# A change to a kernel

A Trainium2 kernel in Tile. Each change is traced through the code before it is run; then its result is given, and at the end why.

## The kernel

This version passes the check below. Parts that the changes do not touch are left out, as marked.

~~~python
from contextlib import ExitStack
import numpy as np
import concourse.bacc as bacc
import concourse.bass as bass
import concourse.tile as tile
from concourse import mybir
from concourse._compat import with_exitstack
from concourse.bass_utils import run_bass_kernel_spmd
from concourse.masks import make_identity
F32 = mybir.dt.float32
I32 = mybir.dt.int32
BF16 = mybir.dt.bfloat16
AF = mybir.ActivationFunctionType
ALU = mybir.AluOpType
AX = mybir.AxisListType
P = 128
B, S, D = 16, 128, 256
NH = 16
NG, GT = 4, 512
ENGINES = {mybir.EngineType.PE, mybir.EngineType.Activation, mybir.EngineType.DVE, mybir.EngineType.Pool}
HUGE = 2.0 ** 100
SENT = -1.0e30
FOUND = 1.0e30
WSLOT = 4352
# ... lines 25 to 29 left out
def flamingo_gated(ctx: ExitStack, tc: tile.TileContext, a, out):
    nc = tc.nc
    const = ctx.enter_context(tc.tile_pool(name="const", bufs=1))
    resid = ctx.enter_context(tc.tile_pool(name="resid", bufs=1))
    xtp = ctx.enter_context(tc.tile_pool(name="xtp", bufs=4))
    wp = ctx.enter_context(tc.tile_pool(name="wp", bufs=4))
    small = ctx.enter_context(tc.tile_pool(name="small", bufs=6))
    row = ctx.enter_context(tc.tile_pool(name="row", bufs=4))
    psum = ctx.enter_context(tc.tile_pool(name="psum", bufs=8, space=bass.MemoryType.PSUM))
    def bank(name):
        return psum.tile([P, 512], F32, tag="ps", name=name)
    def broadcast(ap, n):
        return ap.rearrange("(o n) -> o n", o=1).to_broadcast([P, n])
    xb = [resid.tile([P, D], F32, tag=f"x{b}", name=f"x{b}") for b in range(B)]
    def load_x(b):
        nc.sync.dma_start(out=xb[b], in_=a["x"][b])
    for b in range(2):
        load_x(b)
    gates = const.tile([P, 8], F32, name="gates")
# ... lines 49 to 51 left out
    def gate_x(layer):
        return gates[:, layer : layer + 1]
    def gate_f(layer):
        return gates[:, 4 + layer : 5 + layer]
    ident = const.tile([P, P], F32, name="ident")
    make_identity(nc, ident)
    nhalf = const.tile([P, 1], F32, name="nhalf")
    nc.gpsimd.memset(nhalf, -0.5)
    ones = const.tile([P, P], F32, name="ones")
    nc.gpsimd.memset(ones, 1.0)
    before = const.tile([P, P], F32, name="before")
# ... lines 63 to 65 left out
    def counting(n, step, name):
        i = const.tile([P, n], I32, name=f"{name}i")
        nc.gpsimd.iota(i, pattern=[[step, n]], base=0, channel_multiplier=0)
        f = const.tile([P, n], F32, name=name)
        nc.vector.tensor_copy(f, i)
        return f
    count = counting(P, 1, "count")
    steps = counting(16, P, "steps")
    tiles = counting(2 * B, P, "tiles")
    parti = const.tile([P, 1], I32, name="parti")
    nc.gpsimd.iota(parti, pattern=[[0, 1]], base=0, channel_multiplier=1)
    part = const.tile([P, 1], F32, name="part")
    nc.vector.tensor_copy(part, parti)
    pari = const.tile([P, 1], I32, name="pari")
    nc.vector.tensor_scalar(pari, parti, 4, 1, ALU.arith_shift_right, ALU.bitwise_and)
    parity = const.tile([P, 2], F32, name="parity")
    nc.vector.tensor_copy(parity[:, 1:2], pari)
    nc.vector.tensor_scalar(parity[:, 0:1], parity[:, 1:2], -1.0, 1.0, ALU.mult, ALU.add)
    part1 = const.tile([P, 1], F32, name="part1")
    nc.vector.tensor_scalar(part1, part, 1.0, None, ALU.add)
    sparei = const.tile([P, NBLK1], I32, name="sparei")
    nc.gpsimd.iota(sparei, pattern=[[P, NBLK1]], base=2 * B * S + 1, channel_multiplier=1)
    spare = const.tile([P, NBLK1], F32, name="spare")
# ... lines 89 to 92 left out
    def load_slot(src, cols, name, queue=nc.sync):
        t = wp.tile([P, WSLOT], F32, tag="w", name=name)
        queue.dma_start(out=t[:, 0:cols], in_=src)
        return t
    aw = {}
    def load_attention(layer):
        t = wp.tile([P, WSLOT], F32, tag="w", name=f"aw{layer}")
# ... lines 100 to 123 left out
        for n, at in enumerate((3600, 0)):
# ... lines 125 to 136 left out
    ctxp = ctx.enter_context(tc.tile_pool(name="ctxp", bufs=2))
    ctxT = {}
    def load_context(g):
        t = ctxp.tile([P, 2, GT], F32, tag="ctxT", name="ctxT")
        nc.sync.dma_start(out=t, in_=a["ctxT"][:, :, g * GT : (g + 1) * GT])
        ctxT[g] = t
# ... lines 143 to 147 left out
    def rsqrt(dst, src, eps):
        n = src.shape[-1]
        ve = small.tile([P, n], F32, tag=f"ve{n}", name="ve")
        nc.gpsimd.tensor_scalar(ve, src, eps, 1.0, ALU.add, ALU.mult)
        nc.gpsimd.tensor_tensor(dst, ve, nhalf.to_broadcast([P, n]), ALU.pow)
    def mean_rstd(src, eps=1e-5):
        st = small.tile([P, 6], F32, tag="st", name="st")
        nc.vector.bn_stats(out=st, in_=src)
        mv = small.tile([P, 2], F32, tag="mv", name="mv")
        nc.vector.bn_aggr(out=mv, in_=st)
        rs = small.tile([P, 1], F32, tag="rs", name="rs")
        rsqrt(rs, mv[:, 1:2], eps)
        return mv, rs
    def transposed(src, dst):
        pt = bank("pt")
        for c in range(2):
            nc.tensor.transpose(pt[:, c * P : (c + 1) * P], src[:, c * P : (c + 1) * P], ident)
        nc.scalar.copy(dst, pt[:, 0:256].rearrange("p (c t) -> p c t", c=2))
    class Norm:
        def __init__(self, into, keep=None, store=None):
            self.into, self.keep, self.store = into, keep, store
            self.known, self.rows = {}, {}
        def stats(self, b):
            self.known[b] = mean_rstd(xb[b])
        def apply(self, b):
            mv, rs = self.known.pop(b)
            xn = self.keep[b] if self.keep is not None else row.tile([P, D], F32, tag="xn", name="xn")
            nc.vector.tensor_scalar(xn, xb[b], mv[:, 0:1], rs, ALU.subtract, ALU.mult)
            if self.store is not None:
                nc.sync.dma_start(out=self.store[b * S : (b + 1) * S, :], in_=xn)
            self.rows[b] = xn
        def turn(self, b):
            transposed(self.rows.pop(b), self.into(b))
        def whole(self, b):
            self.stats(b)
            self.apply(b)
            self.turn(b)
    def in_groups(tiles, n, make):
        def into(b):
            if b % n == 0:
                tiles[b // n] = make()
            return tiles[b // n][:, :, b % n * S : (b % n + 1) * S]
        return into
    def add_gated(b, ps, gate):
        nc.vector.scalar_tensor_tensor(xb[b], ps, gate, xb[b], ALU.mult, ALU.add)
    def pipeline(n, *stages):
        for t in range(n + len(stages) - 1):
            for k, stage in enumerate(stages):
                if 0 <= t - k < n:
                    stage(t - k)
    def xattn64(layer, wqk, wvo, bias, after=()):
        G = 2
# ... lines 200 to 203 left out
        with ExitStack() as es:
            gp = es.enter_context(tc.tile_pool(name=f"qkv{layer}", bufs=2))
            ap = es.enter_context(tc.tile_pool(name=f"att{layer}", bufs=2))
            kTs, qTs, vs, xnTs, probs, oTs = {}, {}, {}, {}, {}, {}
            def keys(g, c):
                if c == 0:
                    if g + 1 < NG:
                        load_context(g + 1)
                    kTs[g] = wp.tile([P, WSLOT], F32, tag="w", name="kT")[:, 0:4096].rearrange("p (c t) -> p c t", c=8)
                pk = bank("pk")
                for k in range(2):
                    nc.tensor.matmul(
                        pk, lhsT=wk[:, k, c * P : (c + 1) * P], rhs=ctxT[g][:, k, :], start=(k == 0), stop=(k == 1)
                    )
                nc.scalar.copy(kTs[g][:, c, :], pk)
            def queries(g, c):
                if c == 0:
                    qTs[g] = gp.tile([P, 8, gt], F32, tag="qT", name="qT")
                pq = bank("pq")
                for i in range(2):
                    for k in range(2):
                        nc.tensor.matmul(
                            pq[:, i * gt : (i + 1) * gt], lhsT=wq[:, k, (c + i) * P : (c + i + 1) * P],
                            rhs=xnTs[g][:, k, :], start=(k == 0), stop=(k == 1),
                        )
                nc.scalar.copy(qTs[g][:, c : c + 2, :], pq.rearrange("p (c t) -> p c t", c=2))
            def value_rows(b, n):
                if n == 0:
                    vs[b] = gp.tile([P, NH * 64], F32, tag="v", name="v", bufs=3)
                pv = bank("pv")
                for k in range(2):
                    nc.tensor.matmul(
                        pv, lhsT=ctxT[b // 4][:, k, b % 4 * S : (b % 4 + 1) * S], rhs=wv[:, k, n * 512 : (n + 1) * 512],
                        start=(k == 0), stop=(k == 1),
                    )
                nc.vector.tensor_copy(vs[b][:, n * 512 : (n + 1) * 512], pv)
            norm = Norm(in_groups(xnTs, G, lambda: gp.tile([P, 2, gt], F32, tag="xqT", name="xqT"))).whole
            def scores(b, half):
# ... lines 242 to 254 left out
                for j in range(2):
                    e = ap.tile([P, 4, S], F32, tag="e", name="e", bufs=8)
# ... lines 257 to 259 left out
                    mx = small.tile([P, 4], F32, tag="mx", name="mx")
# ... lines 261 to 264 left out
            def normalise(b):
                for e in probs[b][1].values():
                    rec = small.tile([P, 4], F32, tag="rec", name="rec")
                    nc.vector.tensor_reduce(rec, e, AX.X, ALU.add)
                    nc.vector.reciprocal(rec, rec)
                    nc.gpsimd.tensor_tensor(e, e, rec.unsqueeze(2).to_broadcast([P, 4, S]), ALU.mult)
            def turn(b, half):
                tiles = probs[b][1]
                for j in range(2):
                    e = tiles[half, j]
                    pe = bank("pe")
                    for c in range(4):
                        nc.tensor.transpose(pe[:, c * P : (c + 1) * P], e[:, c, :], ident)
                    eT = ap.tile([P, 4, S], F32, tag="eT", name="eT", bufs=6)
                    nc.scalar.copy(eT, pe.rearrange("p (c q) -> p c q", c=4))
                    tiles[half, j] = eT
            def values(b, half):
                if half == 0:
                    oTs[b] = ap.tile([P, 8, S], F32, tag="oT", name="oT")
# ... lines 284 to 293 left out
            def output(b):
                oT = oTs.pop(b)
                po = bank("po")
                for k in range(8):
                    nc.tensor.matmul(po[:, 0:D], lhsT=oT[:, k, :], rhs=wo[:, k, :], start=(k == 0), stop=(k == 7))
                add_gated(b, po[:, 0:D], gate_x(layer))
            for t in range(B + 7 + len(after)):
                for half in range(2):
# ... lines 302 to 309 left out
                    if 0 <= t - 3 < B:
                        value_rows(t - 3, half)
                    if half == 0 and t < B:
                        norm(t)
                    if 0 <= t - 5 < B:
# ... lines 315 to 322 left out
    def xattn16(layer, bias=None, after=None, joining=None):
        w = aw[layer]
        G = 2
        gt = G * S
        after, logits, choose = after
        with ExitStack() as es:
            gp = es.enter_context(tc.tile_pool(name=f"qkv{layer}", bufs=2))
            ap = es.enter_context(tc.tile_pool(name=f"att{layer}", bufs=2))
            wq, wk, wo, bq, bk, tgbo = (w[k] for k in ("wq", "wk", "wo", "bq", "bk", "tgbo"))
            vbuf = []
            for n in range(3):
                v = gp.tile([P, 8, 48], F32, tag=f"v{n}", name="v", bufs=1)
# ... lines 335 to 337 left out
            def keys(g):
                b = g * G
                cT = ctxT[b // 4][:, :, b % 4 * S : (b % 4 + G) * S]
                kT = gp.tile([P, 2, 2, gt], F32, tag="kT", name="kT", bufs=3)
# ... lines 342 to 355 left out
            def value_rows(b):
# ... lines 357 to 366 left out
                )
                if b % 4 == 3 and (b // 4 + 2 <= NG or layer < 2):
                    load_context((b // 4 + 2) % NG)
            def queries(g):
                qT = gp.tile([P, 2, gt], F32, tag="qT", name="qT")
# ... lines 372 to 384 left out
            def fetch(b):
                src, picks, _ = joining
                joined[b] = []
                for i in range(picks):
                    y = gp.tile([P, D], F32, tag=f"got{i}", name=f"got{i}", bufs=4)
                    r0 = (i * B + b) * S
                    nc.sync.dma_start(out=y, in_=src[r0 : r0 + S, :])
                    joined[b].append(y)
            def join(b):
                if b + 3 < B:
                    fetch(b + 3)
                for i, y in enumerate(joined.pop(b)):
                    add_gated(b, y, joining[2](i, b))
            norm = Norm(in_groups(xnTs, G, lambda: gp.tile([P, 2, gt], F32, tag="xqT", name="xqT")))
            def output_bias(b):
                nc.gpsimd.tensor_tensor(xb[b], xb[b], tgbo, ALU.add)
            def scores(b):
# ... lines 402 to 411 left out
                mx = small.tile([P, NH], F32, tag="mx16", name="mx", bufs=3)
                scored[b] = [], mx
                for j in range(4):
                    sc = banks[j].rearrange("p (c k) -> p c k", c=4)
                    if bias is None:
                        nc.vector.tensor_reduce(mx[:, 4 * j : 4 * j + 4], sc, AX.X, ALU.max, negate=True)
                    else:
                        e = ap.tile([P, 4, S], F32, tag="e", name="e", bufs=12)
# ... lines 420 to 427 left out
            def exps(b):
                tiles, mx = scored.pop(b)
                sums[b] = small.tile([P, NH], F32, tag="sums", name="sums", bufs=3)
                probs[b] = []
                for j, sc in enumerate(tiles):
                    e = sc
                    if bias is None:
                        e = ap.tile([P, 4, S], F32, tag="e", name="e", bufs=8)
# ... lines 436 to 442 left out
            def normalise(b):
                rec = sums.pop(b)
                nc.vector.reciprocal(rec, rec)
                if bias is not None:
                    nc.vector.tensor_scalar(rec, rec, added.pop(b)[1], None, ALU.mult)
                for j, e in enumerate(probs[b]):
                    r = rec[:, 4 * j : 4 * j + 4].unsqueeze(2).to_broadcast([P, 4, S])
                    nc.gpsimd.tensor_tensor(e, e, r, ALU.mult)
            def turn(b):
                for j, e in enumerate(probs[b]):
                    pe = bank("pe")
                    for c in range(4):
                        nc.tensor.transpose(pe[:, c * P : (c + 1) * P], e[:, c, :], ident)
                    eT = ap.tile([P, 4, S], F32, tag="eT", name="eT", bufs=8)
                    if bias is None and j % 2 == 0:
                        nc.vector.tensor_copy(eT, pe.rearrange("p (c q) -> p c q", c=4))
                    else:
                        nc.scalar.copy(eT, pe.rearrange("p (c q) -> p c q", c=4))
                    probs[b][j] = eT
            def values(b):
# ... lines 463 to 472 left out
                oT = ap.tile([P, 2, S], F32, tag="oT", name="oT")
                nc.scalar.copy(oT, av[:, 0:256].rearrange("p (c t) -> p c t", c=2))
                heads[b] = oT
            def output(b):
                oT = heads.pop(b)
                outs[b] = bank("po")
                for k in range(2):
                    nc.tensor.matmul(outs[b][:, 0:D], lhsT=oT[:, k, :], rhs=wo[:, k, :], start=(k == 0), stop=(k == 1))
            def add(b):
                add_gated(b, outs.pop(b)[:, 0:D], gate_x(layer))
            added = {}
            bias_load = bias_make = None
            if bias is not None:
                bias_load, make = bias
                def bias_make(b):
                    added[b] = make(b)
            sign = 1.0 if bias is None else -1.0
            if joining is not None:
                for b in range(3):
                    fetch(b)
            stages = (
# ... lines 494 to 496 left out
                (7, add),
                (0, join if joining is not None else None),
                (0, norm.stats),
                (7, after.stats),
# ... lines 501 to 514 left out
            with tc.manual_schedule(engines=ENGINES):
                for t in range(-1, B + 9):
                    for lag, stage in stages:
                        if stage == value_rows:
                            if t % 2 and (t + 1) // 2 < B // G:
                                keys((t + 1) // 2)
                            if t % 2 == 0 and 0 < t // 2 <= B // G:
                                queries(t // 2 - 1)
                        if stage is not None and 0 <= t - lag < B:
                            stage(t - lag)
    def norm_stage(keep=None):
        xnT = {}
        return Norm(in_groups(xnT, 4, lambda: xtp.tile([P, 2, GT], F32, tag="xnT", name="xnT")), keep), xnT
    def pick_mask(pool, vals, best, k, mask):
        top = pool.tile([P, 8], F32, tag="top", name="top")
        nc.vector.memset(top, SENT)
        nc.vector.tensor_copy(top[:, 0:k], best[:, 0:k])
        rep = pool.tile([P, 16], F32, tag="rep", name="rep")
        nc.vector.match_replace(out=rep, in_to_replace=top, in_values=vals, imm_value=FOUND)
        nc.vector.tensor_scalar(mask, rep[:, 0:8], FOUND, None, ALU.is_equal)
    class Routing:
        def __init__(self, layer, pool, npicks, nblk, wr):
            self.layer, self.pool, self.nblk, self.wr = layer, pool, nblk, wr
            self.masks = [pool.tile([P, B, 8], F32, tag=f"mask{i}", name=f"mask{i}") for i in range(npicks)]
            self.all = self.masks[0]
            if npicks > 1:
                self.all = pool.tile([P, B, 8], F32, name="maskall")
            self.cum = pool.tile([P, B + 1, 8], F32, name="cum")
            nc.gpsimd.memset(self.cum[:, 0, :], 0.0)
        def logits(self, b, xT):
            pr = bank("pr")
            for k in range(2):
                nc.tensor.matmul(pr[:, 0:8], lhsT=xT[:, k, :], rhs=self.wr[:, k, :], start=(k == 0), stop=(k == 1))
            return pr[:, 0:8]
        def choose(self, b, vals):
            best = self.pool.tile([P, 8], F32, tag="best", name="best", bufs=2)
            nc.vector.max(out=best, in_=vals)
            pick_mask(self.pool, vals, best, 1, self.masks[0][:, b, :])
            if len(self.masks) > 1:
                pick_mask(self.pool, vals, best, 2, self.all[:, b, :])
                nc.vector.tensor_tensor(self.masks[1][:, b, :], self.all[:, b, :], self.masks[0][:, b, :], ALU.subtract)
            nc.vector.tensor_tensor(self.cum[:, b + 1, :], self.cum[:, b, :], self.all[:, b, :], ALU.add)
        def solve(self):
            nblk, cum = self.nblk, self.cum
            with tc.tile_pool(name=f"solve{self.layer}", bufs=1) as pool:
                self.fill(pool, nblk, cum)
        def fill(self, pool, nblk, cum):
            pn = bank("pn")
# ... lines 563 to 571 left out
            over = pool.tile([P, 8, 16], F32, name="over")
            ends = []
            for i in range(4):
                t = pool.tile([P, 16], F32, tag=f"ends{i}", name=f"ends{i}")
# ... lines 576 to 587 left out
            place = pool.tile([P, B, 8], F32, name="place")
# ... lines 589 to 593 left out
            at = pool.tile([P, n, B], F32, name="at")
            for i, m in enumerate(self.masks):
                own = pool.tile([P, B, 8], F32, tag="own", name="own")
                nc.vector.tensor_tensor(own, place, m, ALU.mult)
                nc.vector.tensor_reduce(at[:, i, :], own, AX.X, ALU.add)
            ati = pool.tile([P, n * B], I32, name="ati")
            nc.vector.tensor_copy(ati, at.rearrange("p n b -> p (n b)"))
            blki = pool.tile([P, n * B], I32, name="blki")
            nc.vector.tensor_scalar(blki, ati, 7, None, ALU.arith_shift_right)
            rowi = pool.tile([P, n * B], I32, name="rowi")
            nc.vector.tensor_scalar(rowi, ati, P - 1, None, ALU.bitwise_and)
            blk = pool.tile([P, n * B], F32, name="blk")
            nc.vector.tensor_copy(blk, blki)
            row = pool.tile([P, n * B], F32, name="row")
            nc.vector.tensor_copy(row, rowi)
            inblk = pool.tile([P, n * B, nblk], F32, name="inblk")
            nc.vector.tensor_tensor(
                inblk, blk.unsqueeze(2).to_broadcast([P, n * B, nblk]),
                count[:, 0:nblk].unsqueeze(1).to_broadcast([P, n * B, nblk]), ALU.is_equal,
            )
            high = pool.tile([P, n * B, nblk], BF16, name="high")
            nc.vector.tensor_tensor(
                high, inblk, tiles[:, 0 : n * B].unsqueeze(2).to_broadcast([P, n * B, nblk]), ALU.mult
            )
            low = pool.tile([P, n * B, nblk], BF16, name="low")
            nc.vector.tensor_scalar(low, inblk, part1, None, ALU.mult)
            found = bank("found")
            for i in range(n * B):
                hot = pool.tile([P, P], BF16, tag="hot", name="hot", bufs=4)
                nc.vector.tensor_scalar(hot, count, row[:, i : i + 1], None, ALU.is_equal)
                for k, t in enumerate((high, low)):
                    nc.tensor.matmul(
                        found[:, 0:nblk], lhsT=hot, rhs=t[:, i, :],
                        start=(i == 0 and k == 0), stop=(i == n * B - 1 and k == 1),
                    )
            tok = pool.tile([P, nblk], I32, name="tok")
            nc.vector.tensor_scalar(tok, found[:, 0:nblk], -1.0, None, ALU.add)
            self.source = self.pool.tile([P, nblk], I32, name="source")
            nc.vector.tensor_scalar(self.source, tok, B * S - 1, None, ALU.bitwise_and)
            idle = pool.tile([P, nblk], F32, name="idle")
            nc.vector.scalar_tensor_tensor(idle, found[:, 0:nblk], 0.0, spare[:, 0:nblk], ALU.is_equal, ALU.mult)
            self.target = self.pool.tile([P, nblk], I32, name="target")
            nc.vector.tensor_tensor(self.target, tok, idle, ALU.add)
            past = pool.tile([P, nblk, 8], F32, name="past")
            nc.vector.tensor_tensor(
                past, end[:, 8:16].unsqueeze(1).to_broadcast([P, nblk, 8]),
                count[:, 0:nblk].unsqueeze(2).to_broadcast([P, nblk, 8]), ALU.is_le,
            )
            expert = pool.tile([P, nblk], F32, name="expert")
            nc.vector.tensor_reduce(expert, past, AX.X, ALU.add)
            nc.vector.tensor_scalar(expert, expert, 7.0, float(P), ALU.min, ALU.mult)
            self.rows = self.pool.tile([P, nblk], I32, name="rows")
            nc.vector.tensor_scalar(self.rows, expert, part, None, ALU.add)
            self.used = self.pool.tile([P, 1], I32, name="used")
            nc.vector.tensor_copy(self.used, end[:, 15:16])
    def sorted_experts(routing, src, inter, few, lead=None):
        layer, nblk = routing.layer, routing.nblk
        nic = (inter + P - 1) // P
        width = 4 * inter + nic * D
        table = src.rearrange("e p c -> (e p) c")
        cuts = [(i0, min(256, inter - i0)) for i0 in range(0, inter, 256)]
        with ExitStack() as es:
            mp = es.enter_context(tc.tile_pool(name=f"moe{layer}", bufs=2))
            weights, tokens, hidden, hiddenT = {}, {}, {}, {}
            def fetch(out, of, rows, j):
                nc.gpsimd.indirect_dma_start(
                    out=out, out_offset=None, in_=of,
                    in_offset=bass.IndirectOffsetOnAxis(ap=rows[:, j : j + 1], axis=0),
                )
            def load(j):
                load_weights(j)
                load_tokens(j)
            def load_weights(j):
                w = wp.tile([P, WSLOT], F32, tag="w", name=f"we{layer}")
                fetch(w[:, 0:width], table, routing.rows, j)
                weights[j] = w
            def load_tokens(j):
                xr = mp.tile([P, D], F32, tag="xr", name="xr", bufs=5)
                fetch(xr, normed[layer], routing.source, j)
                tokens[j] = xr
            def turn_tokens(j):
                xT = mp.tile([P, 2, P], F32, tag="xT", name="xT")
                transposed(tokens[j], xT)
                tokens[j] = xT
            def gate_up(j, cut):
                i0, m = cut
                wgu = weights[j][:, 0 : 4 * inter].rearrange("p (g c i) -> p c g i", g=2, c=2)
                if i0 == 0:
                    hidden[j] = mp.tile([P, inter], F32, tag="h", name="h")
                pg = bank("pg")
                for k in range(2):
                    nc.tensor.matmul(
                        pg[:, 0 : 2 * m].rearrange("p (g i) -> p g i", g=2), lhsT=tokens[j][:, k, :],
                        rhs=wgu[:, k, :, i0 : i0 + m], start=(k == 0), stop=(k == 1),
                    )
                sg = mp.tile([P, 256], F32, tag="sg", name="sg", bufs=3)
                nc.scalar.activation(sg[:, 0:m], pg[:, 0:m], AF.Silu)
                nc.vector.tensor_tensor(hidden[j][:, i0 : i0 + m], sg[:, 0:m], pg[:, m : 2 * m], ALU.mult)
            def turn_hidden(j):
                h = hidden.pop(j)
                hT = mp.tile([P, nic, P], F32, tag="hT", name="hT")
                for c0 in range(0, nic, 4):
# ... lines 696 to 704 left out
                    if full < n:
                        nc.vector.tensor_copy(hT[0:m, c0 + full, :], pt[0:m, full * P : n * P])
                hiddenT[j] = hT
            def down(j):
                wd = weights.pop(j)[:, 4 * inter : width].rearrange("p (c d) -> p c d", c=nic)
                hT = hiddenT.pop(j)
                pd = bank("pd")
                for ic in range(nic):
                    m = min(P, inter - ic * P)
                    nc.tensor.matmul(
                        pd[:, 0:D], lhsT=hT[0:m, ic, :], rhs=wd[0:m, ic, :], start=(ic == 0), stop=(ic == nic - 1)
                    )
                y = mp.tile([P, D], F32, tag="y", name="y", bufs=3)
                nc.vector.tensor_copy(y, pd[:, 0:D])
                i = nc.gpsimd.indirect_dma_start(
                    out=results[layer], in_=y, in_offset=None,
                    out_offset=bass.IndirectOffsetOnAxis(ap=routing.target[:, j : j + 1], axis=0),
                )
                tc.declare_no_dep(i.ins, group=f"results{layer}", reason="each row of results is written once")
                tc.add_to_no_dep_group(f"results{layer}", i.ins)
            def blocks(first, last, ahead):
                for t in range(first - 1, last + 1):
                    if ahead == 3 and first + 3 <= t + 3 < last:
                        load(t + 3)
                    if first <= t < last:
                        gate_up(t, cuts[0])
                    if first <= t - 1 < last:
                        turn_hidden(t - 1)
                    if first <= t + 1 < last:
                        turn_tokens(t + 1)
                    if first <= t < last:
                        for cut in cuts[1:]:
                            gate_up(t, cut)
                    if first <= t - 1 < last:
                        down(t - 1)
                    if ahead == 2 and first + 2 <= t + 1 < last:
                        load_weights(t + 1)
            for j in range(2):
                load_tokens(j)
            if lead is not None:
                lead()
            used = nc.values_load(routing.used[0:1, 0:1], min_val=1, max_val=nblk, skip_runtime_bounds_check_because="x")
            with tc.If(used > few):
                for j in range(few, nblk):
                    if j < few + 2:
                        load_weights(j)
                    load_tokens(j)
                blocks(few, nblk, 2)
            for j in range(3): load_weights(j)
            load_tokens(2)
            blocks(0, few, 3)
    def shared_expert(t, inter, xnT, gate):
        nic = inter // P
        wgu = t[:, 0 : 4 * inter].rearrange("p (g c i) -> p g c i", g=2, c=2)
        wd = t[:, 4 * inter : 4 * inter + nic * D].rearrange("p (c d) -> p c d", c=nic)
        with tc.tile_pool(name="shared", bufs=2) as mp:
            hTs = {}
            def gate_up(g):
                hTs[g] = mp.tile([P, nic, GT], F32, tag="hT", name="hT")
                for ic in range(nic):
                    ps = [bank("pg"), bank("pu")]
                    for i in range(2):
                        for k in range(2):
                            nc.tensor.matmul(
                                ps[i], lhsT=wgu[:, i, k, ic * P : (ic + 1) * P], rhs=xnT[g][:, k, :],
                                start=(k == 0), stop=(k == 1),
                            )
                    sg = mp.tile([P, GT], F32, tag="sg", name="sg", bufs=3)
                    nc.scalar.activation(sg, ps[0], AF.Silu)
                    nc.vector.tensor_tensor(hTs[g][:, ic, :], sg, ps[1], ALU.mult)
            def down(g):
                hT = hTs.pop(g)
                for i in range(4):
                    pd = bank("pd")
                    for ic in range(nic):
                        nc.tensor.matmul(
                            pd[:, 0:D], lhsT=hT[:, ic, i * S : (i + 1) * S], rhs=wd[:, ic, :],
                            start=(ic == 0), stop=(ic == nic - 1),
                        )
                    add_gated(4 * g + i, pd[:, 0:D], gate)
            pipeline(NG, gate_up, down)
    def attention_ffn0():
        with tc.tile_pool(name="r0", bufs=1) as rp:
            wr = rp.tile([P, 2, 8], F32, name="wr0")
            nc.sync.dma_start(out=wr, in_=a["rw0"])
            routing = Routing(0, rp, 1, NBLK0, wr)
            vals = [rp.tile([P, 16], F32, tag=f"lg{i}", name=f"lg{i}") for i in range(2)]
            for t in vals:
                nc.gpsimd.memset(t, SENT)
            turned = {}
            def into(b):
                turned[b] = rp.tile([P, 2, P], F32, tag="rT", name="rT", bufs=2)
                return turned[b]
            def logits(b):
                nc.vector.tensor_copy(vals[b % 2][:, 0:8], routing.logits(b, turned.pop(b)))
            def choose(b):
                routing.choose(b, vals[b % 2])
            attention0((Norm(into, store=normed[0]), logits, choose))
            routing.solve()
            sorted_experts(routing, a["we0"], 704, FEW0)
        return results[0], 1, lambda i, b: gate_f(0)
    def attention_ffn1(joining):
        with tc.tile_pool(name="r1", bufs=1) as rp:
            wr = rp.tile([P, 2, 8], F32, name="wr1")
            nc.sync.dma_start(out=wr, in_=a["rw1"])
            gb = rp.tile([P, 8], F32, name="gb1")
            nc.sync.dma_start(out=gb, in_=broadcast(a["gb1"], 8))
            routing = Routing(1, rp, 2, NBLK1, wr)
            vals = [rp.tile([P, 16], F32, tag=f"lg{i}", name=f"lg{i}") for i in range(2)]
            for t in vals:
                nc.gpsimd.memset(t, SENT)
            weights = [const.tile([P, B], F32, tag=f"wt{i}", name=f"wt{i}") for i in range(2)]
            xnT = {}
            into = in_groups(xnT, 4, lambda: xtp.tile([P, 2, GT], F32, tag="xnT", name="xnT"))
            known = {}
            def logits(b):
                pr = routing.logits(b, xnT[b // 4][:, :, b % 4 * S : (b % 4 + 1) * S])
                red = small.tile([P, 1], F32, tag="red1", name="red")
                nc.vector.tensor_reduce(red, pr, AX.X, ALU.max, negate=True)
                lg = small.tile([P, 8], F32, tag="lg1", name="lg")
                tot = small.tile([P, 1], F32, tag="tot1", name="tot")
                nc.scalar.activation(lg, pr, AF.Exp, bias=red, accum_out=tot)
                known[b] = lg, tot
            def choose(b):
                lg, tot = known.pop(b)
                nc.vector.reciprocal(tot, tot)
                nc.vector.scalar_tensor_tensor(vals[b % 2][:, 0:8], lg, tot, gb, ALU.mult, ALU.add)
                nc.vector.tensor_tensor(tot, tot, gate_f(1), ALU.mult)
                routing.choose(b, vals[b % 2])
                for t, m in zip(weights, routing.masks):
                    own = small.tile([P, 8], F32, tag="own1", name="own")
                    nc.vector.scalar_tensor_tensor(own, lg, tot, m[:, b, :], ALU.mult, ALU.mult)
                    nc.vector.tensor_reduce(t[:, b : b + 1], own, AX.X, ALU.add)
            attention1((Norm(into, store=normed[1]), logits, choose), joining)
            ws = load_slot(a["we1"][8], 3072, "ws")
            routing.solve()
            def shared():
                shared_expert(ws, 512, xnT, gate_f(1))
            sorted_experts(routing, a["we1"][0:8], 512, FEW1, shared)
        return results[1], 2, lambda i, b: weights[i][:, b : b + 1]
    def attention_ffn2(joining):
        with ExitStack() as es:
            kept = es.enter_context(ExitStack())
            kp = kept.enter_context(tc.tile_pool(name="keep", bufs=1))
            keep = [kp.tile([P, D], F32, tag=f"k{b}", name=f"k{b}") for b in range(B)]
            norm, xnT = norm_stage(keep)
            attention2((norm, None, None), joining)
            yp = es.enter_context(tc.tile_pool(name="soft", bufs=1))
            pb = yp.tile([P, 2048], F32, name="phib")
            nc.sync.dma_start(out=pb, in_=broadcast(a["phib"], 2048))
            phi = load_slot(a["phi"], 4096, "phi")[:, 0:4096].rearrange("p (c n) -> p c n", c=2)
            yt = [yp.tile([P, 2, D], F32, tag=f"yt{c}", name=f"yt{c}") for c in range(8)]
            top = yp.tile([P, B, 2, 32], F32, name="top")
            xtT, ews, ebs, xs, xsT = {}, {}, {}, {}, {}
            def load_experts(n):
                ews[n] = load_slot(a["ew2"][n], 4096, f"ew{n}")[:, 0:4096].rearrange("p (e c d) -> p e c d", e=8, c=2)
            def slots_norm(n, dp):
                for m in range(0 if n == 0 else n + 2, min(8, n + 3)):
                    load_experts(m)
                ebs[n] = dp.tile([P, 2, D], F32, tag="eb", name="eb", bufs=2)
# ... lines 865 to 876 left out
                t = dp.tile([P, 2, D], F32, tag="xs", name="xs", bufs=2)
                nc.vector.tensor_scalar(t, pt.rearrange("p (i d) -> p i d", i=2), -33000.0, 65000.0, ALU.max, ALU.min)
                mv = small.tile([P, 2, 2], F32, tag="mv2", name="mv2")
                for i in range(2):
                    st = small.tile([P, 6], F32, tag="st", name="st")
                    nc.vector.bn_stats(out=st, in_=t[:, i, :])
                    nc.vector.bn_aggr(out=mv[:, i, :], in_=st)
                rs = small.tile([P, 2], F32, tag="rs2", name="rs2")
                rsqrt(rs, mv[:, :, 1], 1e-5)
                nm = small.tile([P, 2], F32, tag="nm2", name="nm2")
# ... lines 887 to 890 left out
            def slots_turn(n, dp):
                x = xs.pop(n)
                pt = bank("pt")
                for i in range(2):
                    for k in range(2):
                        c = 2 * i + k
                        nc.tensor.transpose(pt[:, c * P : (c + 1) * P], x[:, i, k * P : (k + 1) * P], ident)
                t = dp.tile([P, 4, P], F32, tag="xsT", name="xsT", bufs=2)
                nc.scalar.copy(t, pt.rearrange("p (c t) -> p c t", c=4))
                xsT[n] = t
            def slots_expert(n, dp):
                t = xsT.pop(n)
                py = bank("py")
                for i in range(2):
                    for k in range(2):
                        for j in range(4):
                            nc.tensor.matmul(
                                py[32 * j : 32 * (j + 1), i * D : (i + 1) * D],
                                lhsT=t[:, 2 * i + k, 32 * j : 32 * (j + 1)],
                                rhs=ews[n][:, 4 * i + j, k, :], start=(k == 0), stop=(k == 1),
                            )
                nc.vector.tensor_tensor(yt[n], py.rearrange("p (i d) -> p i d", i=2), ebs.pop(n), ALU.add)
            slots = (slots_norm, slots_turn, slots_expert)
            cws = {}
            def fetch(n):
                cw = wp.tile([P, WSLOT], F32, tag="w", name="cw")[:, 0:4096].rearrange("p (i m) -> p i m", i=2)
                nc.sync.dma_start(out=cw, in_=spill[2 * n : 2 * n + 2].rearrange("i p m -> p i m"))
                for i in range(2):
                    cws[2 * n + i] = cw[:, i, :]
            with ExitStack() as es2:
                dp = es2.enter_context(tc.tile_pool(name="disp", bufs=3))
                acc, ds = {}, {}
                def dispatch(u):
                    hf, b = divmod(u, B)
                    lg = dp.tile([P, 1024], F32, tag="lg", name="lg", bufs=2)
# ... lines 926 to 936 left out
                    red = dp.tile([P, 32], F32, tag="red", name="red")
                    nc.vector.tensor_reduce(red, lv, AX.X, ALU.max)
                    d = dp.tile([P, 1024], F32, tag="d", name="d")
# ... lines 940 to 943 left out
                    tot = dp.tile([P, 32], F32, tag="tot", name="tot")
# ... lines 945 to 948 left out
                def gather(u):
# ... lines 950 to 959 left out
                    if b == B - 1:
                        xtT[hf] = dp.tile([P, 2, 1024], F32, tag="xtT", name="xtT", bufs=1)
# ... lines 962 to 974 left out
            with tc.tile_pool(name="comb", bufs=3) as cp:
                cTs, pos = {}, {}
                def combine(b):
                    cw = cws[b]
                    cv = cw.rearrange("t (n p) -> t n p", p=32)
                    red = cp.tile([P, 32], F32, tag="red", name="red")
# ... lines 981 to 985 left out
                    tot = cp.tile([P, 32], F32, tag="tot", name="tot")
# ... lines 987 to 989 left out
                def turn(u):
                    b, q = divmod(u, 4)
                    pt = bank("pt")
                    for c in range(4):
                        nc.tensor.transpose(
                            pt[:, c * P : (c + 1) * P], cws[b][:, (4 * q + c) * P : (4 * q + c + 1) * P], ident
                        )
                    cTs[u] = cp.tile([P, 4, S], F32, tag="cT", name="cT", bufs=5)
                    nc.scalar.copy(cTs[u], pt.rearrange("p (c t) -> p c t", c=4))
                def spread(u):
                    b, q = divmod(u, 4)
                    if q == 0:
                        pos[b] = bank("po")
                    cT = cTs.pop(u)
                    for c in range(4):
                        nc.tensor.matmul(
                            pos[b][:, 0:D], lhsT=cT[:, c, :], rhs=yt[2 * q + c // 2][:, c % 2, :],
                            start=(q == 0 and c == 0), stop=(q == 3 and c == 3),
                        )
                    if q == 3:
                        add_gated(b, pos.pop(b)[:, 0:D], gate_f(2))
# ... lines 1011 to 1013 left out
                for u in range(4 * B + 2):
                    b, q = divmod(u, 4)
                    if q == 0:
                        if b % 2 == 0 and b + 4 < B:
                            fetch(b // 2 + 2)
                        if b + 2 < B:
# ... lines 1020 to 1024 left out
    def attention_ffn3():
        norm, xnT = norm_stage()
        attention3(after=[norm.whole])
        with ExitStack() as es:
            kp = es.enter_context(tc.tile_pool(name="pk", bufs=1))
            pp = es.enter_context(tc.tile_pool(name="pw", bufs=2))
# ... lines 1031 to 1034 left out
            par = kp.tile([P, 6], F32, name="par")
            nc.sync.dma_start(out=par, in_=a["par3"])
            key = kp.tile([P, 32], F32, name="key")
            nc.sync.dma_start(out=key, in_=a["keys3"])
            havg = kp.tile([P, P], F32, name="havg")
# ... lines 1040 to 1045 left out
            blk = kp.tile([P, 4], F32, name="blk")
# ... lines 1047 to 1049 left out
            half = kp.tile([P, 1], F32, name="half")
            nc.gpsimd.memset(half, 0.5)
            def inv_norm(dst, sumsq, n):
                nc.gpsimd.tensor_tensor(dst, sumsq, half.to_broadcast([P, n]), ALU.pow)
                nc.vector.tensor_scalar(dst, dst, 1e-12, None, ALU.max)
                nc.vector.reciprocal(dst, dst)
            k2 = kp.tile([P, 32], F32, name="k2")
            nc.vector.tensor_tensor(k2, key, key, ALU.mult)
            kn = kp.tile([P, 1], F32, name="kn")
            nc.vector.tensor_reduce(kn, k2, AX.X, ALU.add)
            inv_norm(kn, kn, 1)
            kd = kp.tile([P, P], F32, name="kd")
# ... lines 1062 to 1065 left out
            kdT = kp.tile([P, P], F32, name="kdT")
# ... lines 1067 to 1069 left out
            stats = kp.tile([P, 4, NG, 6], F32, name="stats")
            qT = []
            for g in range(NG):
                q = kp.tile([P, 4, GT], F32, tag=f"q{g}", name=f"q{g}")
# ... lines 1074 to 1082 left out
            mv = kp.tile([P, 4, 2], F32, name="mv3")
# ... lines 1084 to 1086 left out
            for b in range(B):
# ... lines 1088 to 1093 left out
                t = kp.tile([P, D], F32, tag=f"eh{b}", name="eh")
                nc.scalar.activation(t, pe[:, 0:D], AF.Gelu)
                eh.append(t)
            def head_mean(dst, src):
                s = kp.tile([P, 1], F32, tag="hs", name="hs")
                nc.vector.tensor_reduce(s, src, AX.X, ALU.add)
                pm = bank("pm")
                nc.tensor.matmul(pm[:, 0:1], lhsT=havg, rhs=s, start=True, stop=True)
                nc.vector.tensor_copy(dst, pm[:, 0:1])
            mean = kp.tile([P, 1], F32, name="mean")
            head_mean(mean, mv[:, :, 0])
            dev = kp.tile([P, 4], F32, name="dev")
# ... lines 1106 to 1108 left out
            var = kp.tile([P, 1], F32, name="var")
            head_mean(var, dev)
            gain = kp.tile([P, 1], F32, name="gain")
            rsqrt(gain, var, 1e-5)
            nc.vector.tensor_tensor(gain, gain, par[:, 4:5], ALU.mult)
            shift = kp.tile([P, 1], F32, name="shift")
            nc.vector.tensor_tensor(shift, mean, gain, ALU.mult)
            nc.vector.tensor_tensor(shift, par[:, 5:6], shift, ALU.subtract)
            scored = [kp.tile([P, 16, 36], F32, tag=f"sc{i}", name=f"sc{i}") for i in range(3)]
# ... lines 1118 to 1120 left out
            def score(b):
                q = qT[b // 4][:, :, (b % 4) * S : (b % 4 + 1) * S]
                both = ctxp.tile([P, 2, 4, S], F32, tag="ctxT", name="both")
# ... lines 1124 to 1129 left out
                rn = pp.tile([P, 16], F32, tag="rn", name="rn", bufs=3)
# ... lines 1131 to 1139 left out
            def pick(b):
                rn, sc = norms.pop(b), raw.pop(b)
                nc.vector.reciprocal(rn, rn)
                w = pp.tile([P, 16, 32], F32, tag="wgt", name="wgt", bufs=3)
                for h in range(16):
                    nc.scalar.activation(w[:, h, :], sc[:, h, 0:32], AF.Exp, scale=rn[:, h : h + 1])
                best = pp.tile([P, 16, 8], F32, tag="best", name="best")
# ... lines 1147 to 1149 left out
                rep = pp.tile([P, 16, 36], F32, tag="rep", name="rep", bufs=1)
# ... lines 1151 to 1155 left out
                tot = pp.tile([P, 16], F32, tag="tot", name="tot")
# ... lines 1157 to 1160 left out
                both = pp.tile([P, 8], F32, tag="both", name="both")
                nc.vector.tensor_tensor(both, tv[:, :, 0], tv[:, :, 1], ALU.mult)
                w0 = pp.tile([P, 8, 8], F32, tag="w0", name="w0")
                nc.vector.tensor_tensor(w0, wv[:, :, 0, 0:8], both.unsqueeze(2).to_broadcast([P, 8, 8]), ALU.mult)
                far = pp.tile([P, 8], F32, tag="far", name="far")
                nc.vector.tensor_reduce(far, wv[:, :, 0, 8:32], AX.X, ALU.add)
                nc.vector.tensor_tensor(far, far, tv[:, :, 0], ALU.mult)
                rest = pp.tile([P, 1], F32, tag="rest", name="rest", bufs=3)
                nc.vector.tensor_reduce(rest, far, AX.X, ALU.add)
                pr = pp.tile([P, 8, 8, 32], F32, tag="pr", name="pr")
# ... lines 1171 to 1175 left out
            def mix(b):
                pr, rest = picked.pop(b)
                we = bank("we")
                for h in range(8):
                    nc.tensor.matmul(
                        we[:, 0:D], lhsT=ident, rhs=pr[:, h].rearrange("p i k -> p (i k)"), start=(h == 0), stop=(h == 7)
                    )
                    if h == 0:
                        nc.tensor.matmul(we[:, D - 1 : D], lhsT=ident, rhs=rest, start=False, stop=False)
                ew = pp.tile([P, D], F32, tag="ew", name="ew")
                nc.vector.tensor_tensor(ew, eh[b], we[:, 0:D], ALU.mult)
                mixed[b] = ew
            def apply(b):
                eT = pp.tile([P, 2, P], F32, tag="eT", name="eT")
                transposed(mixed.pop(b), eT)
                po = bank("po")
                for k in range(2):
                    nc.tensor.matmul(po[:, 0:D], lhsT=eT[:, k, :], rhs=wu[:, k, :], start=(k == 0), stop=(k == 1))
                add_gated(b, po[:, 0:D], gate_f(3))
                nc.sync.dma_start(out=out[b], in_=xb[b])
# ... lines 1196 to 1204 left out
    def attention1(after, joining):
        load_attention(1)
        with tc.tile_pool(name="rel", bufs=3) as rp:
            loaded = {}
            def load(b):
                m = rp.tile([P, S], a["mask"].dtype, tag="m", name="m")
                nc.sync.dma_start(out=m, in_=a["mask"][b])
                r = rp.tile([P, S], F32, tag="r", name="r")
                nc.sync.dma_start(out=r, in_=a["rel"][b])
                loaded[b] = m, r
            def make(b):
                m, r = loaded.pop(b)
                mf = rp.tile([P, S], F32, tag="mf", name="mf")
                nc.gpsimd.tensor_scalar(mf, m, -1.0, HUGE, ALU.add, ALU.mult)
                f = rp.tile([P, 1], F32, tag="f", name="f")
                nc.vector.tensor_reduce(f, mf, AX.X, ALU.max)
                nc.vector.tensor_scalar(f, f, -1.0, None, ALU.is_ge)
                nc.vector.scalar_tensor_tensor(r, r, 0.25, mf, ALU.mult, ALU.add)
                return r, f
            xattn16(1, (load, make), after, joining)
    def attention3(after):
        wa = load_slot(a["wqk3"], 4096, "wqk3", nc.gpsimd)
        wb = load_slot(a["wvo3"], 4096, "wvo3", nc.gpsimd)
        with tc.tile_pool(name="kpm", bufs=1) as rp:
            m = rp.tile([P, B, S], a["mask_k"].dtype, name="mk")
            nc.sync.dma_start(out=m, in_=a["mask_k"].unsqueeze(0).to_broadcast([P, B, S]))
            def bias(b):
                mf = rp.tile([P, S], F32, tag="mf", name="mf", bufs=2)
                nc.vector.tensor_scalar(mf, m[:, b, :], -HUGE, None, ALU.mult)
                return mf
            xattn64(3, wa, wb, bias, after)
    def attention0(after):
        xattn16(0, after=after)
    def attention2(after, joining):
        load_attention(2)
        xattn16(2, after=after, joining=joining)
    attention_ffn2(attention_ffn1(attention_ffn0()))
    attention_ffn3()
def _rows(w, c):
    n = w.shape[-1]
    return w.reshape(*w.shape[:-2], c, P, n).swapaxes(-3, -2).reshape(*w.shape[:-2], P, c * n)
def _head_slots(w):
    o = np.zeros((*w.shape[:-1], NH, 32), w.dtype)
    o[..., 0:16] = w.reshape(*w.shape[:-1], NH, 16)
    return o.reshape(*w.shape[:-1], NH * 32)
def _attention(wq, bq, wk, bk, wv, wo):
    return np.concatenate(
        [
            _rows(_head_slots(wq), 2), _rows(_head_slots(wk), 2), _rows(wv, 2), _rows(_head_slots(wo.T).T, 4),
            _head_slots(bq).reshape(4, P).T, _head_slots(bk).reshape(4, P).T,
        ],
        axis=-1,
    )
def _experts(gate, up, down):
    inter = gate.shape[1]
    nic = -(-inter // P)
    d = np.zeros((down.shape[0], nic * P, down.shape[1]), down.dtype)
    d[:, :inter] = down.swapaxes(1, 2)
    return np.concatenate([_rows(gate.swapaxes(1, 2), 2), _rows(up.swapaxes(1, 2), 2), _rows(d, nic)], axis=-1)
def layout(i):
# ... lines 1265 to 1268 left out
    arrays = dict(
# ... lines 1270 to 1272 left out
        ctxT=i["ctx_1024"].reshape(B * S, 2, P).transpose(2, 1, 0),
# ... lines 1274 to 1299 left out
        par3=np.concatenate(
            [
                i["L3_ffn_bq"].reshape(4, P).T,
                np.tile(i["L3_ffn_bn_gamma"], 2)[:, None], np.tile(i["L3_ffn_bn_beta"], 2)[:, None],
# ... lines 1304 to 1309 left out
def kernel(**inputs):
    arrays = {f"in_{k}": v for k, v in layout(inputs).items()}
    nc = bacc.Bacc("TRN2", target_bir_lowering=False, num_devices=1)
    args = {
        k[3:]: nc.dram_tensor(k, v.shape, mybir.dt.from_np(v.dtype), kind="ExternalInput").ap()
        for k, v in arrays.items()
    }
    out = nc.dram_tensor("out_x", (B, S, D), F32, kind="ExternalOutput").ap()
    with tile.TileContext(nc) as tc:
        flamingo_gated(tc, args, out)
    r = run_bass_kernel_spmd(nc, [arrays], core_ids=[0])
    return r.results[0]["out_x"]
~~~

## The check

Each version is built for the chip and then run in the instruction-level simulator with its race detector on. The run must end, and the outputs must be finite and agree with the reference within bounds. A version can fail by a data race, a semaphore race, a deadlock, NaN or inf, wrong values, a read of memory that it has not written, or a refusal by the build. The simulator fills memory that was never written with NaN and refuses most reads of bytes that still belong to an earlier tile. Tile gives a tile its slot at its first write; tiles of one tag take their slots in the order in which the code first writes them, while other ready work may be reordered; a deadlock over slots is found when the kernel is built.

## Change 1, to the kernel above

~~~diff
--- before.py
+++ after.py
@@ -740,7 +740,7 @@
                     if ahead == 2 and first + 2 <= t + 1 < last:
                         load_weights(t + 1)
             for j in range(2):
-                load_tokens(j)
+                load_weights(j)
             if lead is not None:
                 lead()
             used = nc.values_load(routing.used[0:1, 0:1], min_val=1, max_val=nblk, skip_runtime_bounds_check_because="x")
@@ -750,8 +750,8 @@
                         load_weights(j)
                     load_tokens(j)
                 blocks(few, nblk, 2)
-            for j in range(3): load_weights(j)
-            load_tokens(2)
+            for j in range(3): load_tokens(j)
+            load_weights(2)
             blocks(0, few, 3)
     def shared_expert(t, inter, xnT, gate):
         nic = inter // P
~~~

### Trace

1. The diff, in order.
 - Hunk 1, before `lead()`: `load_tokens(j)` becomes `load_weights(j)` for j = 0, 1. Touches tag "w" of `wp` (4 bufs), tag "xr" of `mp` (5 bufs), `routing.rows`, `weights`.
 - Hunk 2, after the `If`: `for j in range(3): load_tokens(j)` then `load_weights(2)`. Same tags, `routing.source`, `tokens`, `normed[layer]`. No PSUM tile, shape or explicit semaphore changes.

2. Does anything read a weight or token before it exists? After the `If`, `blocks(0, few, 3)` starts at t = -1 with only `turn_tokens(1 + t)`, that is block 0. `tokens[0..2]` are set just above by the new loop. At t = 0, `gate_up(0, cuts[0])` reads `weights[0]`, set before `lead()`. At t = 1 `weights[1]` is read, and at t = 2 `weights[2]`. Every index 0, 1, 2 is loaded once for each dictionary, and from 3 on `load(t + 3)` does both. No entry is missing or doubled.

3. Are the gather offsets ready for the hoisted weights? `fetch(w[:, 0:width], table, routing.rows, j)` reads `self.rows`, written in `fill` by `nc.vector.tensor_scalar(self.rows, expert, part, None, ALU.add)`. `routing.solve()` precedes `sorted_experts` in both callers, and Tile tracks that read after write. The table is an input, so nothing writes it. The width is 4*704 + 6*256 = 4352 for layer 0, exactly `WSLOT`, and 4*512 + 4*256 = 3072 for layer 1.

4. Slots of "w" in layer 0. The attention weights' last readers are in `xattn16`, earlier in the code. Weights 0 and 1 now take two of the four slots and keep them through the `If`. Inside, `if j < few + 2: load_weights(j)` asks for few and few+1: 2 + 2 = 4. Does a third inner load starve? `load_weights(t + 1)` under `ahead == 2` first fires at t = few+1, placed after `down(t - 1)` = `down(few)`, whose `weights.pop` and matmuls are the last use of block few. So the inner blocks circulate through two slots. A middle trip t loads t+1 after block t-1 is finished, leaving only t and t+1 live beside 0 and 1. The last trip loads nothing and `down(nblk - 1)` closes the last tile.

5. Slots in layer 1, where `ws = load_slot(a["we1"][8], ...)` is also in "w". First writes go ws, w0, w1: three. If the attention tile still occupied one that would be four, and its readers are all earlier code. `lead()` calls `shared_expert(ws, ...)`, whose final `down` is before the `If`, so ws is released without needing any later load. Within the `If`, few and few+1 then fit. Could `lead()` wait for w0 or w1? It reads `wgu`, `wd` and `xnT`, and neither w0 nor w1, so no cycle forms.

6. After the `If`, `load_weights(2)` needs a third slot. If the branch ran, its tiles end with `down`; if it did not, two slots are free apart from 0 and 1. Then at t = 0 `load(3)` takes the fourth. At t = 1 `load(4)` is written ahead of `down(0)`: does the Pool queue block what frees the slot? `down(0)` frees weights 0 by PE matmuls; before those come gate_up, hidden turning and a PSUM bank, none of which uses Pool. Only the scatter of `y` follows on Pool, and `y` has 3 buffers. So block 0's slot comes back.

7. Slots of "xr". The branch formerly shared five with tokens 0 and 1; now all five are free to it. A sixth inner load, if any, waits for `turn_tokens(few)`, which needs only token few, PE and ScalarE. Afterward 0, 1, 2 are live, then `load(3)` makes four, with 0 turned at t = -1. `load(4)` fits as well. No cycle.

8. Does moving the token gather alter its ordering with DRAM? `fetch(xr, normed[layer], routing.source, j)` now follows the branch. The Trainium skill's DMA page says completion needs the full semaphore, not queue position; `normed` is written by tracked stores in `Norm.apply`, and moving its reader later keeps that dependency. The branch only reads `normed` and scatters to `results`, a different buffer. Outstanding weight DMAs across the branch are consumed by tracked matmul reads of `weights[0]` and `weights[1]`.

9. Weighing. Values and arithmetic are unchanged, and no new operand type, size or PSUM access appears. The left-out part of `turn_hidden` is untouched by the diff. The riskiest new thing is holding weights 0 and 1 over the `If`, which fits exactly: `if j < few + 2` limits the branch to two, and its further load comes after `down(t - 1)`. Forecast: it passes.

Verdict before the run: it passes the check (chance of passing: 90 in 100).

### Result

The version deadlocked.

~~~text
DeadlockException: Deadlock detected!
Tile ctxT_4642 (needed by I-4643, InstDMACopy from kernel.py::141) is waiting for a slot of tag 'ctxT' (without tag= or offset=, a tile's tag is its name) of pool 'ctxp' (bufs=2); all of that tag's slots are held by ctxT_1788, ctxT_2326.
Tile we0_2797 (needed by I-2796, BassTileConditionalBlock from kernel.py::747) is waiting for a slot of tag 'w' of pool 'wp' (bufs=4); only 2 of that tag's slots are held (by we0_2781, we0_2785), but this control-flow block can't start until as many are free as its body uses.
If the tiles on a line above must be live at the same time, raise bufs= for their tag or give some of them another tag.
  line 1318, in kernel: with tile.TileContext(nc) as tc:
~~~

## Trying a fix

The second line of the message names the fault: `we0_2781` and `we0_2785`, weights 0 and 1 of layer 0, hold two of the four "w" slots, and the `If` cannot start with two free, so its body counts for more than two. Step 4 counted live tiles, but the body writes a new one for each block from `few` to `nblk`; a third is enough. The hoisted `load_weights(j)` over `range(2)` set this off: their readers stand after the `If`. The "ctxT" line is likely only later work stuck behind it. A repair can leave one more slot free. The kernel before held two of five "xr" slots there, so a body of three blocks is likely; hoisting weight 0 alone leaves three, without more SBUF.

~~~diff
--- before.py
+++ after.py
@@ -740,6 +740,5 @@
                     if ahead == 2 and first + 2 <= t + 1 < last:
                         load_weights(t + 1)
-            for j in range(2):
-                load_weights(j)
+            load_weights(0)
             if lead is not None:
                 lead()
@@ -752,4 +751,5 @@
                 blocks(few, nblk, 2)
             for j in range(3): load_tokens(j)
+            load_weights(1)
             load_weights(2)
             blocks(0, few, 3)
~~~

At the `If` only weight 0 stays in "w", so three slots are free, and in layer 1 `ws` is released by `lead()`. Afterwards weights 1 and 2 join, `load(3)` takes the fourth slot, and `load(4)` waits for `down(0)` as before; each weight is loaded once. The risk is the count: `FEW0` and `NBLK0` are not printed, and a body that needs four slots would deadlock again. The former "xr" holding speaks against that. Chance of passing: 86 in 100.

The patched version passed the check.

The run confirms that the block starts with only weight 0 held in "w"; it was the simulator's check, not a run on a chip. With two slots free the block of layer 0 could not start and with three it could, so its body uses three. Three blocks had been inferred from the "xr" slots, since `NBLK0` and `FEW0` are not printed. The patch cures the fault. It gives up the early gather of weight 1, so half of the hoist remains.

## Why change 1 failed

The deciding rule stands in the message: a control-flow block "can't start until as many are free as its body uses". By step 4's count of live tiles two slots were enough, and with two free the block could not start. In the starting kernel `for j in range(3): load_weights(j)` stood after the `If`, so no weights of blocks 0 to 2 were held while it waited to start.

On a chip. The build stops while the instructions are being ordered, so no program exists and nothing reaches a chip.

The trace in hindsight. Step 4 went wrong: "So the inner blocks circulate through two slots." It counted tiles live at one time and assumed that slots freed inside the branch serve later loads there. Tile schedules everything inside an `If` as one unit. That, with a fresh `wp.tile` in every `load_weights`, should have raised the question of what the block needs before it can start. The guard `if j < few + 2` limits only the opening loads; `first + 2 <= t + 1 < last` adds one for each further block.

Step 5's "few and few+1 then fit" repeats the mistake, as does step 9's "which fits exactly". Step 7 lets "a sixth inner load, if any," wait for `turn_tokens(few)` inside the block, but there all five slots were free to it, and no run reported a wait for "xr". The old placement of the token loads was itself a clue: the block had started with three "xr" slots free. The patched version leaves as many in "w", and passed.

To carry over. When a change holds tiles of a tag across a `tc.If`, compare the slots left free with those that the body uses of that tag. The number of tiles that the body allocates is a safe count; the number live at once in code order can be too low, as here.
